# A change to a kernel

A Trainium2 kernel in raw Bass for eight cores. Each change is traced through the code before it is run; then its result is given, and at the end why.

## The inputs

From the reference program:

~~~python
kernel_name = 'mk_seq_postln_d2_jaxref_r4_9bd314'
~~~

The reference program's inputs, by name, type and shape, before any split over the cores:

~~~text
L0_attn_x: float32 [16, 512, 256]
L0_attn_w_qkv: float32 [256, 3072]
L0_attn_w_out: float32 [1024, 256]
L0_ffn_theta: float32 [256, 256]
L0_ffn_phi: float32 [256, 256]
L0_ffn_theta_noise: float32 [256, 256]
L0_ffn_phi_noise: float32 [256, 256]
L1_attn_wq: float32 [256, 256]
L1_attn_wk: float32 [256, 256]
L1_attn_wv: float32 [256, 256]
L1_attn_wgq: float32 [256, 128]
L1_attn_wgk: float32 [256, 128]
L1_attn_wgv: float32 [256, 128]
L1_attn_r_out_w: float32 [128, 256]
L1_attn_gate_local_w: float32 [16, 16]
L1_attn_gate_remote_w: float32 [16, 16]
L1_attn_w_out: float32 [256, 256]
L1_ffn_w_gate: float32 [704, 256]
L1_ffn_w_up: float32 [704, 256]
L1_ffn_w_down: float32 [256, 704]
~~~

## The kernel

This version passes the check below. Parts that the changes do not touch are left out, as marked.

~~~python
from contextlib import ExitStack
import numpy as np
from concourse import mybir
FP32 = mybir.dt.float32
FP32R = mybir.dt.float32r
BF16 = mybir.dt.bfloat16
ACT = mybir.ActivationFunctionType
ALU = mybir.AluOpType
AX = mybir.AxisListType
P = 128
D = 256
DC = D // P
W = 64
SEQ = 512
GT = 256
GROUPS = SEQ // GT
TILES = GT // P
BLOCKS = GT // W
QUAD = 4
HEADS = 16
PAIRS = HEADS // 2
NEG = -3.0e38
MASK_STEPS = 12
EPS = 1e-5
class At:
    def __init__(self, n):
        self.n = n
        self.g = n % GROUPS
        self.b = n % 2
    def after(self, per, k):
        return self.n * per + k
    def next(self):
        return At(self.n + 1)
    def prev(self):
        return At(self.n - 1)
def split_product(nc, out, terms, first=True, last=True):
    for n, ((lh, ll), (rh, rl)) in enumerate(terms):
        nc.tensor.matmul(out, lh, rh, start=(first and n == 0), stop=False)
# ... lines 39 to 44 stand in the diff
def wait_alone(engine, semaphore, value, passed):
    engine.wait_ge(semaphore, value)
    engine.sem_inc(passed, 1)
def ahead(at, j, k, end):
    if j + k < BLOCKS:
        return at, j + k
    return None if end else (at.next(), j + k - BLOCKS)
def behind(at, j, k):
    if j >= k:
        return at, j - k
    return None if at.n == 0 else (at.prev(), j - k + BLOCKS)
def tile_behind(at, j, k):
    block = behind(at, j, k)
    return (block[0], block[1] // 2) if block and block[1] % 2 else None
def block(stage, k, *args):
    def run(at, j, end):
        of = ahead(at, j, k, end) if k >= 0 else behind(at, j, -k)
        if of:
            stage(*of, *args)
    return run
def tile(stage, k):
    def run(at, j, end):
        of = tile_behind(at, j, -k)
        if of:
            stage(*of)
    return run
def group(stage, k, *args):
    def run(at, j, end):
        if k == 0:
            stage(at, *args)
        elif not end:
            stage(at.next(), *args)
    return run
def only(n, stage, *args):
    def run(at, j, end):
        if at.n == n:
            stage(*args)
    return run
def emit_blocks(groups, schedule):
    for n in range(groups):
        for j in range(BLOCKS):
            for run in schedule[j]:
                run(At(n), j, n == groups - 1)
def emit_steps(stages, count, first, last):
    for i in range(first, last + 1):
        for stage, k in stages:
            if 0 <= i + k < count:
                stage(At(i + k))
class Weights:
    pass
def build_identity(nc, ident):
    zeroed = nc.alloc_semaphore("ident_zeroed")
    with nc.Block() as block:
        @block.gpsimd
        def _(pool):
            nc.gpsimd.memset(ident[:], 0.0).then_inc(zeroed, 1)
            pool.wait_ge(zeroed, 1)
            nc.gpsimd.affine_select(ident[:], ident[:], pattern=[[-1, P]], compare_op=ALU.not_equal,
                                    fill=1.0, base=0, channel_multiplier=1)
# ... lines 104 to 110 left out
        for kind, at, own in ((0, 0, True), (1, W, True), (2, 0, True), (0, W, False), (1, 0, False)):
# ... lines 112 to 128 left out
def key_window(KT, c, g, j, rows=slice(0, P)):
    own = (g * BLOCKS + j) * W
    if (g, j) == (0, 0):
        return KT[rows, c, 0:2 * W]
    if j % 2:
        return KT[rows, c, own - W:own + W]
    both = KT[rows, c, own - W:own + W].rearrange("p (b k) -> p b k", b=2)
    return both[:, ::-1, :]
def half(h):
    return slice(h * W, (h + 1) * W)
def phase_attention0(nc, ident, X, x, masks, w_qkv, w_out, region, overlay, others, phases, ffn):
    DH = 64
    INNER = HEADS * DH
    IC = INNER // P
    assert IC == PAIRS
    GROUPS_ALL = len(X)
    BLOCKS_ALL = GROUPS_ALL * BLOCKS
    x_v = x.rearrange("(n t p) d -> n p t d", t=TILES, p=P)
    with ExitStack() as ctx:
        def sb(name, shape, dt=FP32, at=ctx):
            return at.enter_context(nc.sbuf_tensor("a_" + name, shape, dt))
        def bank(name):
            return ctx.enter_context(nc.psum_tensor("a_" + name, [P, 512], FP32))
        def sem(name):
            return nc.alloc_semaphore("a_" + name)
        Wq, Wo = region.projections, region.output
        with ExitStack() as early:
            staged = [sb(f"staged{i}", [P, DC, INNER], at=early) for i in range(3)]
            staged_o = sb("staged_o", [P, IC, D], at=early)
        AO = [sb("att_h", [P, IC, P], FP32R), sb("att_l", [P, IC, P], FP32R)]
        E = [[sb(f"probs{b}{k}", [P, QUAD, 2 * W]) for k in range(2)] for b in range(2)]
        Sm = [sb(f"scores{k}", [P, QUAD, 2 * W]) for k in range(2)]
        PT = [sb(f"probsT{k}", [P, QUAD, 2 * W]) for k in range(2)]
        QT = [sb(f"q{g}", [P, PAIRS, GT]) for g in (1, 0)][::-1]
        Vs = sb("v_shifted", [P, GROUPS * TILES, INNER])
        mhalf = sb("minus_half", [P, 1])
        xT = [sb("xT_h", [P, DC, GT], FP32R), sb("xT_l", [P, DC, GT], FP32R)]
        KT = sb("kT", [P, IC, SEQ])
        Va = sb("v", [P, GROUPS * TILES, INNER])
        negmax = sb("negmax", [P, 2, QUAD])
        sums = sb("sums", [P, 2, 2, QUAD])
        inv = sb("inv", [P, 2, 2, QUAD])
        stats = sb("stats", [P, 6])
        mv = sb("mean_var", [P, 2])
        rstd = sb("rstd", [P, 2])
        PIECES = [(i, first * INNER // 4, last * INNER // 4)
                  for i, first, last in ((0, 0, 1), (0, 1, 2), (0, 2, 4), (1, 0, 2), (1, 2, 4), (2, 0, 2), (2, 2, 4))]
        parts = [tuple(w[:, :, first:last] for w in (staged[i], Wq[i][0], Wq[i][1])) for i, first, last in PIECES]
        O_PARTS = len(parts)
        parts += [tuple(w[:, half * IC // 2:(half + 1) * IC // 2, :] for w in (staged_o, Wo[0], Wo[1])) for half in range(2)]
        w_v = w_qkv.rearrange("(c p) n -> p c n", p=P)
        o_v = w_out.rearrange("(c p) n -> p c n", p=P)
        sources = [w_v[:, :, i * INNER + first:i * INNER + last] for i, first, last in PIECES]
        sources += [o_v[:, half * IC // 2:(half + 1) * IC // 2, :] for half in range(2)]
        def pieces_used(kind, n):
            i = "qkv".index(kind)
            end = (n % 2 + 1) * INNER // 2 if kind == "v" else (n + 1) * INNER // 4
            return next(k + 1 for k, (of, first, last) in enumerate(PIECES) if of == i and end <= last)
        scoreB = [bank(f"score{k}") for k in range(2)]
        transB = [bank(f"trans{k}") for k in range(2)]
        fillB = [bank(f"fill{k}") for k in range(2)]
# ... lines 190 to 195 stand in the diff
        free = QT[0][:].rearrange("p c t -> p (c t)")
        squares = [free[:, t * 2 * D:(t + 1) * 2 * D] for t in range(TILES)]
        sq_sum = [free[:, 2 * TILES * D + n * TILES * D:2 * TILES * D + (n + 1) * TILES * D].rearrange("p (t d) -> p t d", t=TILES) for n in PHASED]
        FFN_DVE = {(0, 0, 0): (phases.angles,), (0, 0, 1): (phases.turns_off, 0), (0, 1, 0): (phases.turns_off, 1),
                   (0, 1, 1): (phases.turns_off, 2), (0, 2, 0): (phases.within_half_turn,), (0, 3, 0): (ffn.scales, 0),
                   (1, 0, 0): (ffn.scales, 1), (1, 0, 1): (ffn.rounds, 0, 0), (1, 1, 0): (ffn.rounds, 0, 1),
                   (1, 2, 0): (ffn.rounds, 0, 2), (1, 3, 0): (ffn.rounds, 0, 3), (2, 0, 0): (ffn.scales, 2),
                   (2, 0, 1): (ffn.rounds, 1, 0), (2, 1, 0): (ffn.rounds, 1, 1), (2, 2, 0): (ffn.rounds, 1, 2),
                   (2, 2, 1): (phases.lows,), (2, 3, 0): (ffn.rounds, 1, 3), (3, 0, 1): (ffn.rounds, 2, 0), (3, 1, 0): (ffn.rounds, 2, 1),
                   (3, 2, 1): (phases.residual, At(0), sq_sum[0])}
        FFN_POOL = {(0, 3): (ffn.over_scale, 0), (1, 1): (ffn.over_scale, 1), (2, 1): (ffn.times_scale, 0),
                    (2, 3): (ffn.over_scale, 2), (3, 0): (ffn.times_scale, 1)}
        FFN_ACT = {(1, 0): (0, 0), (1, 2): (0, 1), (2, 0): (1, 0), (2, 2): (1, 1), (3, 0): (2, 0), (3, 2): (2, 1)}
        def mixed_heads(k):
            return resB[k][:, 0:MIXED].rearrange("p (u q) -> p u q", u=QUAD)
        x_loaded = [sem(f"x_loaded{n}") for n in range(GROUPS_ALL)]
        w_loaded = [sem(f"w_loaded{i}") for i in range(len(parts))]
        w_high, w_low = sem("w_high"), sem("w_low")
        mask_step = sem("mask_step")
        xT_done = sem("xT_done")
        xh_done = sem("xh_done")
        xl_done = sem("xl_done")
        q_proj, k_proj, v_proj = sem("q_proj"), sem("k_proj"), sem("v_proj")
        q_out = sem("q_out")
        k_out, v_out = sem("k_out"), sem("v_out")
        vs_top, vs_bottom = sem("vs_top"), sem("vs_bottom")
        scored = sem("scored")
        masked = sem("masked")
        expd = sem("expd")
        inverted = sem("inverted")
        normed = sem("normed")
        transposed = sem("transposed")
        pT_out = sem("pT_out")
        mixed = sem("mixed")
        ah_out = sem("ah_out")
        al_out = sem("al_out")
        projected = sem("projected")
        added = sem("added")
        stated = sem("stated")
        aggregated = sem("aggregated")
        stats_seen = sem("stats_seen")
        varied = sem("varied")
        rooted = sem("rooted")
        finished = sem("finished")
        phases.noise, phases.turns = [Va[:, TILES + i, :].rearrange("p (c n) -> p c n", c=DC) for i in range(2)]
        FIRST, LAST = At(0), At(GROUPS_ALL - 1)
        FILL = [[("x", 0)], [("q", 0), ("q", 1), ("q", 2)], [("q", 3), ("k", 0)], [("k", 1), ("k", 2)],
                [("k", 3)], [("v", 0), ("v", 1)], [("v", 2)], [("v", 3)]]
        ORDER = [job for jobs in FILL for job in jobs]
        EVACUATED = {"x": (xl_done, 1), "q": (q_out, 4), "k": (k_out, 4), "v": (v_out, 4)}
        def fill_bank(at, kind, n):
            return fillB[(at.g * len(ORDER) + ORDER.index((kind, n))) % 2]
        with nc.Block() as block:
            @block.sync
            def _(sp):
                def shift(at):
                    t0 = at.g * TILES
                    sp.wait_ge(v_out, at.after(4, 4))
                    wait_earlier(sp, mixed, at.after(8, -8))
# ... lines 255 to 260 left out
                for i, (to, _, _) in enumerate(parts):
# ... lines 262 to 275 left out
            def _(pool):
# ... lines 277 to 292 left out
                for n in range(GROUPS_ALL):
                    for j in range(BLOCKS):
# ... lines 295 to 311 left out
            def _(act):
# ... lines 313 to 342 left out
                def body():
                    for n in range(GROUPS_ALL):
                        at, g = At(n), n % GROUPS
                        end = n == LAST.n
                        for j in range(BLOCKS):
                            after = ahead(at, j, 1, end)
                            if after:
                                exps(*after, 0)
                            if end and j in PHASE_BLOCK:
# ... lines 352 to 361 left out
                            if not end:
# ... lines 363 to 372 left out
                            if not end:
                                for job in FILL[2 * j + 1]:
                                    fill(at.next(), *job)
                                if n == 0 and j == BLOCKS - 1:
                                    phases.sines(act)
                                if n == LAST.n - 1 and j == BLOCKS - 2:
                                    act.wait_ge(q_proj, 4 * GROUPS_ALL)
                                    phases.highs(act)
                            else:
# ... lines 382 to 387 left out
                                if j == BLOCKS - 2:
# ... lines 389 to 393 left out
            def _(dve):
                def maximum(at, j, k, first=False):
                    dve.wait_ge(scored, at.after(8, 2 * j + k + 1))
                    if not first:
                        dve.wait_ge(expd, at.after(8, 2 * j + k - 1))
                    masked_lowest(nc, Sm[k], negmax[:, k, :], scoreB[k], masks, at.g, j).then_inc(masked, 1)
# ... lines 400 to 428 left out
                for k in range(2):
                    maximum(FIRST, 0, k, first=True)
# ... lines 431 to 453 left out
                def body():
                    for n in range(GROUPS_ALL):
                        at, g = At(n), n % GROUPS
                        end = n == LAST.n
                        for j in range(BLOCKS):
                            t = j // 2
                            if n == 0 and j == 1:
                                others.vector(dve)
                            if not end:
                                for job in FILL[2 * j]:
                                    fill(at.next(), *job)
                            elif j in PHASE_BLOCK:
                                m = At(PHASE_BLOCK[j])
                                phases.low(dve, m, phase_bank[m.n, 0], xT)
                            for k in range(2):
                                after = ahead(at, j, 1, end)
                                if after:
                                    inverse(*after, k)
                                after = ahead(at, j, 2, end)
                                if after:
                                    maximum(*after, k)
                            before = tile_behind(at, j, 1)
                            if before:
                                statistics(*before)
                            for k in range(2):
                                dve.wait_ge(ah_out, at.after(8, 2 * j + k + 1))
                                cols = slice((j % 2) * W, (j % 2) * W + W)
                                nc.vector.tensor_tensor(AO[1][:, 4 * k:4 * k + 4, cols], mixed_heads(k),
                                                        AO[0][:, 4 * k:4 * k + 4, cols].bitcast(FP32),
                                                        ALU.subtract).then_inc(al_out, 1)
                            if n == LAST.n and j == BLOCKS - 1:
                                phases.residual(dve, At(1), sq_sum[1])
                            if not end:
                                for job in FILL[2 * j + 1]:
                                    fill(at.next(), *job)
                            elif j in PHASE_BLOCK:
                                m = At(PHASE_BLOCK[j])
                                for u in range(TILES):
                                    phases.sums(dve, m, u, squares, sq_sum[m.n])
                            ffn_work(n, j, 0)
                            if j % 2:
                                dve.wait_ge(projected, at.after(2, t + 1))
                                nc.vector.tensor_tensor(X[n][:, t, :], outB, X[n][:, t, :], ALU.add).then_inc(added, 1)
                            if before:
                                normalise(*before)
                            ffn_work(n, j, 1)
                body()
            @block.tensor
            def _(pe):
                def fill(at, kind, n, first=False):
                    b = fill_bank(at, kind, n)
                    i = ORDER.index((kind, n))
                    if i >= 2:
                        before, m = ORDER[i - 2]
                        freed, per = EVACUATED[before]
                        pe.wait_ge(freed, at.after(per, m + 1))
                    elif not first:
                        before, m = ORDER[i - 2]
# ... lines 512 to 523 stand in the diff
                    if first and i:
                        pe.wait_ge(w_low, pieces_used(kind, n))
                    if kind in "qk":
                        for h in range(2):
                            f = (2 * n + h) * P
                            last = split_product(nc, b[:, h * GT:(h + 1) * GT],
                                                 [([w[:, c, f:f + P] for w in Wq["qk".index(kind)]], [v[:, c, :] for v in xT])
                                                  for c in range(DC)])
                        last.then_inc(q_proj if kind == "q" else k_proj, 1)
                    if kind == "v":
                        t, half = divmod(n, 2)
                        f = half * 512
                        split_product(nc, b[:], [([v[:, c, t * P:(t + 1) * P] for v in xT],
                                                  [w[:, c, f:f + 512] for w in Wq[2]]) for c in range(DC)]).then_inc(v_proj, 1)
                def scores(at, j, first=False):
                    if j == 0:
                        pe.wait_ge(q_out, at.after(4, 4))
                        pe.wait_ge(k_out, at.after(4, 4))
                    if not first:
                        pe.wait_ge(masked, at.after(8, 2 * j))
                    for u in range(QUAD):
                        for k in range(2):
                            c = QUAD * k + u
                            for h in range(2):
                                last = nc.tensor.matmul(scoreB[k][half(h ^ k), u * P:(u + 1) * P],
                                                        QT[at.g][half(h), c, j * W:(j + 1) * W],
                                                        key_window(KT, c, at.g, j, half(h)), start=True, stop=True)
                            if u == QUAD - 1:
                                last.then_inc(scored, 1)
                for kind, n in ORDER:
                    if (kind, n) == ("v", 0):
                        scores(FIRST, 0, first=True)
                    fill(FIRST, kind, n, first=True)
                scores(FIRST, 1)
                def body():
                    for n in range(GROUPS_ALL):
                        at, g = At(n), n % GROUPS
                        end = n == LAST.n
# ... lines 562 to 567 stand in the diff
                                ins.then_inc(transposed, 1)
                            if not end:
                                for job in FILL[2 * j]:
                                    fill(at.next(), *job)
                            elif j in PHASE_BLOCK:
                                m = At(PHASE_BLOCK[j])
                                if m.n == 0:
                                    pe.wait_ge(v_out, 4 * GROUPS_ALL)
                                else:
                                    pe.wait_ge(phases.squared, m.after(TILES, -1))
                                phases.transposes(pe, m, phase_bank[m.n, 0])
                            after = ahead(at, j, 2, end)
# ... lines 580 to 585 stand in the diff
                            values = (Va if j % 2 else Vs)[:, g * TILES + t, :]
                            for k in range(2):
                                pe.wait_ge(pT_out, at.after(8, 2 * j + k + 1))
                                wait_earlier(pe, al_out, at.after(8, 2 * j + k - 1))
                                if j % 2 == 0 and k == 0:
                                    wait_earlier(pe, added, at.after(2, t))
                                for u in range(QUAD):
                                    c = QUAD * k + u
                                    for h in range(2):
                                        head = slice(h * W, (h + 1) * W)
                                        ins = nc.tensor.matmul(resB[k][head, u * W:(u + 1) * W],
                                                               values[:, c * P + h * W:c * P + (h + 1) * W],
                                                               PT[k][:, u, half(h ^ k)], start=True, stop=True)
                                ins.then_inc(mixed, 1)
                            if not end:
                                for job in FILL[2 * j + 1]:
                                    fill(at.next(), *job)
                            elif j in PHASE_BLOCK:
                                m = At(PHASE_BLOCK[j])
                                wait_earlier(pe, phases.squared, m.after(TILES, 0))
                                for u in range(TILES):
                                    phases.product(pe, m, u, phase_bank[m.n, 1 + u], xT)
                            if j % 2:
# ... lines 609 to 614 stand in the diff
                                                         for c in range(k * QUAD, (k + 1) * QUAD)], first=k == 0, last=k == 1)
                                ins.then_inc(projected, 1)
                body()
def phases_layer(nc, keep, ident, X, theta, phi, theta_noise, phi_noise):
    def sb(name, shape, dt=FP32):
        return keep.enter_context(nc.sbuf_tensor("b_" + name, shape, dt))
    def sem(name):
        return nc.alloc_semaphore("b_" + name)
    layer = Weights()
    stats, mv = [[sb(f"{name}{b}", [P, TILES, n]) for b in range(2)] for name, n in (("stats", 6), ("mean_var", 2))]
    rstd, offset = [[sb(f"{name}{b}", [P, TILES]) for b in range(2)] for name in ("rstd", "offset")]
    mhalf, mone = sb("minus_half", [P, TILES]), sb("minus_one", [P, TILES])
    loaded, step, sined = sem("angles_loaded"), sem("angle_step"), sem("sined")
    weights_low = sem("weights_low")
    xT_done, multiplied = sem("xT_done"), sem("multiplied")
    xh_done, squared, sized, finished = sem("xh_done"), sem("squared"), sem("sized"), sem("finished")
    xl_done, summed, added, stated = sem("xl_done"), sem("summed"), sem("added"), sem("stated")
    aggregated, varied = sem("aggregated"), sem("varied")
    stats_seen = sem("stats_seen")
    set_up, root_step, rooted = sem("set_up"), sem("root_step"), sem("rooted")
    angle = layer.angle = sb("angle", [P, DC, 2 * D])
    def weights(region):
        layer.parts = [region.enter_context(nc.sbuf_tensor(f"b_w_{part}", [P, DC, 2 * D], FP32R)) for part in "hl"]
    def sync(sp):
        for to, half, src in ((layer.angle, 0, theta), (layer.angle, 1, phi), (layer.noise, 0, theta_noise), (layer.noise, 1, phi_noise)):
            sp.dma_start(to[:, :, half * D:(half + 1) * D],
                         src.rearrange("(c p) n -> p c n", p=P)).then_inc(loaded, 16)
    C1 = 6.28125
    C2 = float(np.float32(np.float16(2 * np.pi - C1)))
    C3 = float(2 * np.pi - C1 - C2)
    ROUND = 1.5 * 2.0 ** 23
    def angles(dve):
        angle, noise, turns = layer.angle, layer.noise, layer.turns
        dve.wait_ge(loaded, 64)
        nc.vector.tensor_tensor(angle[:], angle[:], noise[:], ALU.add).then_inc(step, 1)
        dve.wait_ge(step, 1)
        nc.vector.tensor_scalar(turns[:, :, 0:D], angle[:, :, 0:D], 1 / (2 * np.pi), 0.25, ALU.mult, ALU.add)
        nc.vector.tensor_scalar(turns[:, :, D:2 * D], angle[:, :, D:2 * D], 1 / (2 * np.pi), None, ALU.mult).then_inc(step, 1)
        dve.wait_ge(step, 2)
        nc.vector.tensor_scalar(turns[:], turns[:], ROUND, ROUND, ALU.add, ALU.subtract).then_inc(step, 1)
    def turns_off(dve, i):
        dve.wait_ge(step, 3 + i)
        nc.vector.scalar_tensor_tensor(layer.angle[:], layer.turns[:], -(C1, C2, C3)[i], layer.angle[:],
                                       ALU.mult, ALU.add).then_inc(step, 1)
    def within_half_turn(dve):
        angle = layer.angle
        dve.wait_ge(step, 6)
        nc.vector.tensor_scalar(angle[:, :, 0:D], angle[:, :, 0:D], np.pi / 2, None, ALU.add).then_inc(step, 1)
        dve.wait_ge(step, 7)
        nc.vector.tensor_scalar(angle[:], angle[:], 3.1415925, -3.1415925, ALU.min, ALU.max).then_inc(step, 1)
    def sines(act):
        act.wait_ge(step, 8)
        nc.scalar.activation(layer.angle[:], layer.angle[:], ACT.Sin).then_inc(sined, 1)
    def highs(act):
        act.wait_ge(sined, 1)
        nc.scalar.copy(layer.parts[0][:], layer.angle[:]).then_inc(sined, 1)
    def lows(dve):
        dve.wait_ge(sined, 2)
        nc.vector.tensor_tensor(layer.parts[1][:], layer.angle[:], layer.parts[0][:].bitcast(FP32),
                                ALU.subtract).then_inc(weights_low, 1)
    def transposes(pe, at, bank):
        for t in range(TILES):
            for c in range(DC):
                last = nc.tensor.transpose(bank[:, c * GT + t * P:c * GT + t * P + P], X[at.n][:, t, c * P:(c + 1) * P], ident[:])
        last.then_inc(xT_done, 1)
    def high(act, at, bank, xT, again=False):
# ... lines 681 to 748 left out
def attention1_constants(nc, keep):
# ... lines 750 to 764 left out
    def late(region):
        weights.head_v = region.enter_context(nc.sbuf_tensor("c_head_v", [P, LP, CH, DH1], FP32))
        weights.latent_masks = region.enter_context(nc.sbuf_tensor("c_lat_masks", [P, GROUPS * TILES, LAT], FP32))
        weights.pooled_xT = region.enter_context(nc.sbuf_tensor("c_pooled_xT", [P, DC, 2, LAT], FP32))
    def lay_gates(region):
        weights.gates = region.enter_context(nc.sbuf_tensor("c_w_gates", [P, 2, DC, CH, DH1], FP32))
# ... lines 771 to 814 left out
def attention1_weights(nc, constants, wq, wk, wv, wgq, wgk, wgv, r_out_w, gate_local_w, gate_remote_w, w_out):
# ... lines 816 to 820 left out
    def projections(region):
        weights.projections = [region.enter_context(nc.sbuf_tensor(f"c_w_{part}", [P, DC, NW], FP32R)) for part in "hl"]
    def output(region):
        weights.output = [region.enter_context(nc.sbuf_tensor(f"c_wout_{part}", [P, DC, D], FP32R)) for part in "hl"]
    def used_as_loaded(region):
        weights.latent = region.enter_context(nc.sbuf_tensor("c_w_latent", [P, DC, 2 * P], FP32))
        weights.remote = region.enter_context(nc.sbuf_tensor("c_w_remote", [P, D], FP32))
    def staging(region):
        weights.staged = region.enter_context(nc.sbuf_tensor("c_stage", [P, DC, NW], FP32))
        weights.staged_o = region.enter_context(nc.sbuf_tensor("c_stage_o", [P, DC, D], FP32))
    def sync(sp):
        chunks = "(c p) n -> p c n"
        for src, at in ((wq, 0), (wk, D), (wv, 2 * D), (wgq, 3 * D)):
# ... lines 834 to 858 left out
def phase_attention1(nc, ident, X, masks, w, split, phases, ffn, inputs):
    GROUPS_ALL = len(X)
    GL = GT // POOLED
    with ExitStack() as ctx:
# ... lines 863 to 896 left out
        E = [[sb(f"probs{b}{k}", [P, QUAD, 2 * W]) for k in range(2)] for b in range(BLOCKS)]
        negmax = sb("negmax", [P, 2, QUAD])
        sums = sb("sums", [P, BLOCKS, 2, QUAD])
        inv = sb("inv", [P, BLOCKS, 2, QUAD])
# ... lines 901 to 906 left out
        scoreB = [bank(f"score{k}") for k in range(2)]
# ... lines 908 to 917 left out
        COUNT = {kind: sum(k == kind for k, _ in ORDER) for kind, _ in ORDER}
# ... lines 919 to 947 left out
        al_out = sem("al_out")
# ... lines 949 to 956 left out
        FIRST, LAST = At(0), At(GROUPS_ALL - 1)
# ... lines 958 to 971 left out
        sq_sum = [E[BLOCKS - 1][k][:].rearrange("p u k -> p (u k)").rearrange("p (t d) -> p t d", t=TILES) for k in range(2)]
# ... lines 973 to 975 left out
        with nc.Block() as engines:
            @engines.sync
            def _(sp):
# ... lines 979 to 989 left out
            def _(pool):
# ... lines 991 to 1044 left out
            def _(act):
# ... lines 1046 to 1106 left out
                def after_first(stage):
                    return lambda at, j, end: stage(at, j, end) if at.n else None
                def weight_jobs(last):
                    def run(at, j, end):
                        if end == last:
# ... lines 1112 to 1128 left out
                for k in range(2):
                    probs_out(LAST, BLOCKS - 1, k)
# ... lines 1131 to 1137 left out
            def _(dve):
                def mask_scores(at, j, k, first=False):
                    dve.wait_ge(scored, at.after(8, 2 * j + k + 1))
                    if not first:
                        dve.wait_ge(expd, at.after(8, 2 * j + k - 1))
                    masked_lowest(nc, Sm[k], negmax[:, k, :], scoreB[k], masks, at.g, j).then_inc(masked, 1)
# ... lines 1144 to 1207 left out
                def attention_low(at, t):
                    dve.wait_ge(ah_out, at.after(2, t + 1))
                    nc.vector.tensor_tensor(AO[1][:], gated[2][:], AO[0][:].bitcast(FP32), ALU.subtract).then_inc(al_out, 1)
# ... lines 1211 to 1249 left out
                for k in range(2):
                    mask_scores(FIRST, 0, k, first=True)
# ... lines 1252 to 1261 left out
                def weight_lows(last):
                    def run(at, j, end):
                        if end == last:
# ... lines 1265 to 1274 left out
                def input_scales():
                    def run(at, j, end):
# ... lines 1277 to 1318 left out
            def _(pe):
# ... lines 1320 to 1322 left out
                def fill(at, kind, n):
# ... lines 1324 to 1338 left out
                    if kind == "x":
                        if at.n:
                            pe.wait_ge(phases.finished, at.n + 1)
                        for t in range(TILES):
                            for c in range(DC):
                                last = nc.tensor.transpose(b[:, c * GT + t * P:c * GT + t * P + P],
                                                           X[at.n][:, t, c * P:(c + 1) * P], ident[:])
                    if kind == "q":
                        pe.wait_ge(xl_done, at.after(1, 1))
                    if kind in "qk":
                        for c in range(DC):
                            last = project(b[:, c * GT:(c + 1) * GT], (0 if kind == "q" else D) + c * P)
                    if kind == "v":
                        for t in range(TILES):
                            last = split_product(nc, b[:, t * D:(t + 1) * D],
                                                 [([v[:, c, t * P:(t + 1) * P] for v in xT],
                                                   [w[:, c, 2 * D:3 * D] for w in Wp]) for c in range(DC)])
                    if kind == "l":
                        pe.wait_ge(pooled, at.after(2, 2))
                        project(b[:, 0:GT], 3 * D)
                        for c in range(DC):
                            nc.tensor.matmul(b[:, GT:GT + LAT], Wg[:, c, 0:P], xpT[:, c, 0, :], start=(c == 0), stop=(c == DC - 1))
                        for c in range(DC):
                            last = nc.tensor.matmul(b[:, GT + LAT:GT + LAT + P], xpT[:, c].rearrange("p a l -> p (a l)"),
                                                    Wg[:, c, P:2 * P], start=(c == 0), stop=(c == DC - 1))
                    if kind == "g":
                        pe.wait_ge(q_out, at.after(1, 1))
                        for c in range(DC):
                            last = nc.tensor.matmul(b[:, c * GT:(c + 1) * GT], gates[:, n, c].rearrange("p h d -> p (h d)"),
                                                    QT[:, c, :], start=True, stop=True)
                    if kind == "s":
                        pe.wait_ge(gkv_out, at.after(1, 1))
                        last = nc.tensor.matmul(b[:], GQ[:, n * P:(n + 1) * P], GK[:].rearrange("p h l -> p (h l)"),
                                                start=True, stop=True)
                    if kind == "t":
                        pe.wait_ge(lnormed, at.after(2, n + 1))
                        pairs = lE[n][:].rearrange("p (u a) l -> p u (a l)", a=2)
                        for u in range(LP):
                            last = nc.tensor.transpose(b[:, u * P:(u + 1) * P], pairs[:, u, :], ident[:])
                    if kind == "m":
                        pe.wait_ge(lPT_out, at.after(2, 2))
                        for u in range(LP):
                            last = nc.tensor.matmul(b[:, 0:GT], GV[:, u, :], lPT[:, u, :], start=(u == 0), stop=(u == LP - 1))
                    if kind == "r":
                        pe.wait_ge(rT_out, at.after(1, 1))
                        for c in range(DC):
                            last = nc.tensor.matmul(b[:, c * GT:(c + 1) * GT], Wr[:, c * P:(c + 1) * P], RT[:],
                                                    start=True, stop=True)
                    last.then_inc(filled[kind], 1)
                def scores(at, j, first=False):
                    if j % 2 == 0:
                        pe.wait_ge(q_spread, at.after(4, j + 2))
                    if j == 0:
                        pe.wait_ge(k_out, at.after(1, 1))
                    if not first:
                        pe.wait_ge(masked, at.after(8, 2 * j))
                    for u in range(QUAD):
                        c, pair = divmod(u, 2)
                        for k in range(2):
                            for h in range(2):
                                last = nc.tensor.matmul(scoreB[k][half(h), u * P:(u + 1) * P],
                                                        Qh[at.b][half(k), c, 2 * pair + h, j * W:(j + 1) * W],
                                                        key_window(KT, c, at.g, j, half(k)), start=True, stop=True)
                            if u == QUAD - 1:
                                last.then_inc(scored, 1)
                def project_tile(at, t):
# ... lines 1405 to 1417 stand in the diff
                scores(FIRST, 1)
                for n in LATE:
                    for t in range(TILES):
                        phases.product(pe, At(n), t, late_bank[n, 1 + t], late_xT[n % 2])
                for job in FIRST_ORDER[9:]:
                    fill(FIRST, *job)
                def transposes(at, j):
                    for k in range(2):
                        pe.wait_ge(normed, at.after(8, 2 * j + k + 1))
                        for u in range(QUAD):
                            ins = nc.tensor.transpose(transB[k][:, u * P:(u + 1) * P], E[j][k][:, u, :], ident[:])
                        ins.then_inc(transposed, 1)
                def mix_values(at, j):
                    if j == 0:
                        pe.wait_ge(v_out, at.after(1, 1))
                        for shifted in v_shift:
                            pe.wait_ge(shifted, at.after(16, 16))
                    if j % 2 == 0:
                        wait_earlier(pe, added, at.after(2, j // 2 - 1))
                    values = Va if j % 2 else Vs
                    out = mixed_tile(at.n, j // 2)
                    pe.wait_ge(pT_out, at.after(8, 2 * j + 2))
                    for c in range(DC):
                        for parity in range(2):
                            for u in range(QUAD):
                                k, pair = divmod(u, 2)
                                rows = slice(u * 2 * DH1, (u + 1) * 2 * DH1)
                                ins = nc.tensor.matmul(out[rows, c, (j % 2) * W:(j % 2 + 1) * W],
                                                       values[parity][:, at.g * TILES + j // 2, c * P + rows.start:c * P + rows.stop],
                                                       PT[k][:, 2 * c + pair, half(parity)],
                                                       start=(parity == 0), stop=(parity == 1))
                    ins.then_inc(mixed, 1)
                def weight_jobs(last):
                    def run(at, j, end):
                        if end == last:
                            for m in range(W_JOBS):
                                fill(at.next(), "w", m)
                    return run
                emit_blocks(GROUPS_ALL, [
                    [block(transposes, -1), group(fill, 1, "x", 0), block(scores, 2), group(fill, 1, "q", 0),
                     group(fill, 1, "l", 0), block(mix_values, -1)],
                    [block(transposes, -1), group(fill, 1, "s", 0), group(fill, 1, "s", 1), block(scores, 2),
                     group(fill, 1, "k", 0), group(fill, 1, "g", 0), block(mix_values, -1), tile(project_tile, -2)],
                    [block(transposes, -1), group(fill, 1, "v", 0), group(fill, 1, "g", 1), block(mix_values, -1),
                     block(scores, 2), group(fill, 1, "t", 0), group(fill, 1, "t", 1), weight_jobs(True)],
                    [block(transposes, -1), group(fill, 1, "m", 0), block(scores, 2), group(fill, 1, "r", 0),
                     block(mix_values, -1), only(LAST.n, transposes, LAST, BLOCKS - 1), tile(project_tile, -2),
                     weight_jobs(False)],
                ])
                mix_values(LAST, BLOCKS - 1)
                for m in EARLY:
                    fill(At(GROUPS_ALL), "f", m)
                project_tile(LAST, TILES - 1)
                pe.wait_ge(masked, LAST.after(8, 8))
                pe.wait_ge(pT_out, LAST.after(8, 8))
                for part in range(2):
                    inputs.gate_up(pe, At(0), part)
BLK = 16
HALF_STEP = 1.5 * 2.0 ** 22
# ... lines 1477 to 1482 left out
def ffn_weights(nc, keep, ident, w_gate, w_up, w_down):
# ... lines 1484 to 1511 left out
    def rest(keep):
        weights.down = keep.enter_context(nc.sbuf_tensor("d_w2", [P, FC, D], FP32))
# ... lines 1514 to 1573 left out
    def transposes(pe, i, bank):
        part, tiles = weights.jobs[i][0:2]
        pe.wait_ge(quantised, part + 1)
        for t, src in enumerate(tiles):
            ins = nc.tensor.transpose(bank[:, t * P:(t + 1) * P], src, ident[:])
        ins.then_inc(turned, 1)
    def high(act, i, bank):
        _, _, n, h, _ = weights.jobs[i]
        act.wait_ge(turned, i + 1)
        nc.scalar.copy(h, bank[:, 0:n]).then_inc(highed, 1)
    def low(dve, i, bank):
        _, _, n, h, l = weights.jobs[i]
# ... lines 1586 to 1599 left out
def ffn_inputs(nc, keep, early, ident, x, w):
# ... lines 1601 to 1665 left out
    def transposes(pe, at, bank):
        pe.wait_ge(quantised, at.after(1, 1))
        for c in range(DC):
            ins = nc.tensor.transpose(bank[:, c * P:(c + 1) * P], xq[at.n % QUANTISED][:, c * P:(c + 1) * P], ident[:])
# ... lines 1670 to 1696 left out
def phase_fp4_ffn(nc, ident, x, w, inputs, y, y_stored):
# ... lines 1698 to 1705 left out
    with ExitStack() as ctx:
# ... lines 1707 to 1749 left out
        LAST = TILES_ALL - 1
# ... lines 1751 to 1754 left out
        with nc.Block() as block:
            @block.sync
            def _(sp):
# ... lines 1758 to 1762 left out
            def _(pe):
# ... lines 1764 to 1771 left out
                def h_transposes(at):
                    pe.wait_ge(hquant, at.after(1, 1))
                    wait_earlier(pe, hT_out, at.after(1, 0))
                    for c in range(FC):
                        ins = nc.tensor.transpose(hB[:, c // 3, (c % 3) * P:(c % 3 + 1) * P],
                                                  hq[at.b][:, c * P:(c + 1) * P], ident[:])
# ... lines 1778 to 1788 left out
            def _(act):
# ... lines 1790 to 1809 left out
            def _(pool):
# ... lines 1811 to 1833 left out
            def _(dve):
# ... lines 1835 to 1894 left out
def build_program(nc, L0_attn_x, L0_attn_w_qkv, L0_attn_w_out, L0_ffn_theta, L0_ffn_phi, L0_ffn_theta_noise,
# ... lines 1896 to 1901 left out
    INNER = L0_attn_w_out.shape[0]
    with ExitStack() as keep:
        def sb(name, shape, dt=FP32, at=keep):
            return at.enter_context(nc.sbuf_tensor(name, shape, dt))
        ident = sb("ident", [P, P])
# ... lines 1907 to 1909 left out
        phases = phases_layer(nc, keep, ident, X, L0_ffn_theta, L0_ffn_phi, L0_ffn_theta_noise, L0_ffn_phi_noise)
        split = attention1_weights(nc, constants, L1_attn_wq, L1_attn_wk, L1_attn_wv, L1_attn_wgq, L1_attn_wgk,
                                   L1_attn_wgv, L1_attn_r_out_w, L1_attn_gate_local_w, L1_attn_gate_remote_w, L1_attn_w_out)
        ffn = ffn_weights(nc, keep, ident, L1_ffn_w_gate, L1_ffn_w_up, L1_ffn_w_down)
        PROJECTION = 2 * DC * INNER
        first = Weights()
        with ExitStack() as region:
            first.projections = [[sb(f"a_w{name}_{part}", [P, DC, INNER], FP32R, region) for part in "hl"] for name in "qkv"]
            first.output = [sb(f"a_wout_{part}", [P, INNER // P, D], FP32R, region) for part in "hl"]
# ... lines 1919 to 1935 left out
        with ExitStack() as region:
            sb("region", [P, 3 * PROJECTION + 2 * INNER // P * D], at=region)
            build_identity(nc, ident)
            with nc.cleanup_on_exit():
                phase_attention0(nc, ident, X, x, masks, L0_attn_w_qkv, L0_attn_w_out, first, split, constants, phases, ffn)
            ffn.rest(region)
            with ExitStack() as early:
                inputs = ffn_inputs(nc, region, early, ident, X, ffn)
            with nc.cleanup_on_exit():
                phase_attention1(nc, ident, X, masks, constants, split, phases, ffn, inputs)
            sb("inputs_kept", [P, inputs.SIZE], at=region)
            phase_fp4_ffn(nc, ident, X, ffn, inputs, out.rearrange("b n d -> (b n) d"), out_stored)
# ... lines 1948 to 1964 left out
~~~

## The check

Each version is built for the chip and then run in the instruction-level simulator with its race detector on. The run must end, and the outputs must be finite and agree with the reference within bounds. A version can fail by a data race, a semaphore race, a deadlock, NaN or inf, wrong values, a read of memory that it has not written, or a refusal by the build. The simulator fills memory that was never written with NaN and refuses most reads of bytes that still belong to an earlier tile. The race detector takes semaphore waits and drains, with what follows from them, as order. Queue order serves between TensorE's matmuls and transposes, except in the row-tile case below; on another engine it does not order a compute instruction's write after an earlier compute instruction's read, whatever the distance. It also counts as data races, when nothing orders them, two engines on one PSUM bank and 32-partition quadrant, reads included; two matmuls from different row tiles of one tiling mode into one bank and quadrant; and two Pool instructions in which different Q7 cores both read or both write the same 16 partitions, the cores being counted from each operand's start partition. A wait on an engine's compute instruction covers its earlier compute instructions. Most reads of SBUF or PSUM bytes last written under another tensor's name are refused, padding included.

## Change 1, to the kernel above

~~~diff
--- before.py
+++ after.py
@@ -39,6 +39,10 @@
         nc.tensor.matmul(out, lh, rl, start=False, stop=False)
         ins = nc.tensor.matmul(out, ll, rh, start=False, stop=(last and n == len(terms) - 1))
     return ins
+def keep_busy(nc, out, ident, count):
+    plain = ident[:].bitcast(BF16)
+    for _ in range(count):
+        nc.tensor.matmul(out, plain[:, 0:P], plain, start=True, stop=True)
 def wait_earlier(engine, semaphore, value):
     if not isinstance(value, int) or value > 0:
         engine.wait_ge(semaphore, value)
@@ -190,6 +194,8 @@
         resB = [bank(f"res{k}") for k in range(2)]
         MIXED = QUAD * W
         outB = resB[0][:, MIXED:MIXED + D]
+        spare = scoreB[0][:, 0:2 * P]
+        IDLE = [45, 8, 20, 8]
         PHASED = range(2)
         PHASE_BLOCK = {0: 0, 1: 1}
         phase_bank = {(n, i): fillB[(n * 3 + i) % 2] for n in PHASED for i in range(3)}
@@ -512,12 +518,16 @@
                         freed, per = EVACUATED[before]
                         pe.wait_ge(freed, at.after(per, m + 1 - per))
                     if kind == "x":
+                        if first:
+                            keep_busy(nc, spare, ident, 16)
                         pe.wait_ge(x_loaded[at.n], 16)
                         for t in range(TILES):
                             for c in range(DC):
                                 last = nc.tensor.transpose(b[:, c * GT + t * P:c * GT + t * P + P],
                                                            X[at.n][:, t, c * P:(c + 1) * P], ident[:])
                         last.then_inc(xT_done, 1)
+                        if first:
+                            keep_busy(nc, spare, ident, 14)
                         return
                     if i == 1:
                         pe.wait_ge(xl_done, at.after(1, 1))
@@ -562,6 +572,8 @@
                         for j in range(BLOCKS):
                             t = j // 2
                             for k in range(2):
+                                if end and j == BLOCKS - 1:
+                                    keep_busy(nc, spare, ident, 8)
                                 pe.wait_ge(normed, at.after(8, 2 * j + k + 1))
                                 for u in range(QUAD):
                                     ins = nc.tensor.transpose(transB[k][:, u * P:(u + 1) * P], E[j % 2][k][:, u, :], ident[:])
@@ -580,6 +592,8 @@
                             if after:
                                 scores(*after)
                             if j == 0:
+                                wait_earlier(pe, al_out, at.after(8, 0))
+                                keep_busy(nc, resB[1][:, MIXED:MIXED + 2 * P], ident, IDLE[n])
                                 pe.wait_ge(v_out, at.after(4, 4))
                                 pe.wait_ge(vs_top, at.after(16, 16))
                                 pe.wait_ge(vs_bottom, at.after(16, 16))
@@ -609,6 +623,8 @@
                                 if n == 0 and t == 0:
                                     pe.wait_ge(w_low, len(parts))
                                 for k in range(2):
+                                    if end and j == BLOCKS - 1:
+                                        keep_busy(nc, spare, ident, 14)
                                     pe.wait_ge(al_out, at.after(8, 2 * j + k + 1))
                                     ins = split_product(nc, outB,
                                                         [([a[:, c, :] for a in AO], [w[:, c, :] for w in Wo])
@@ -1405,13 +1421,17 @@
                     pe.wait_ge(al_out, at.after(2, t + 1))
                     split_product(nc, projected_tile(at.n, t), [([a[:, c, :] for a in AO], [w[:, c, :] for w in Wo])
                                                       for c in range(DC)]).then_inc(projected, 1)
+                spare = scoreB[1][:, 0:2 * P]
+                keep_busy(nc, spare, ident, 6)
                 for job in FIRST_ORDER[0:3]:
                     fill(FIRST, *job)
+                    keep_busy(nc, spare, ident, 8)
                 pe.wait_ge(before_finished, 1)
                 for n in LATE:
                     phases.transposes(pe, At(n), late_bank[n, 0])
                 for job in FIRST_ORDER[3:7]:
                     fill(FIRST, *job)
+                    keep_busy(nc, spare, ident, 8)
                 scores(FIRST, 0, first=True)
                 for job in FIRST_ORDER[7:9]:
                     fill(FIRST, *job)
~~~

### Trace

1. Hunks, in order.
   - `keep_busy`: `count` matmuls from `ident` viewed as bf16, each with `start=True, stop=True` and no semaphore.
   - Phase 0 names: `spare = scoreB[0][:, 0:2 * P]` and `IDLE` with four entries.
   - Phase 0 `fill`, kind "x", when `first`: 16 dummies before the `x_loaded` wait and 14 after the transposes, into scoreB[0].
   - Phase 0 last block: 8 dummies before each `normed` wait, into scoreB[0].
   - Phase 0, j == 0: a wait on `al_out` for 8n, then IDLE[n] dummies into resB[1] columns 256 to 511.
   - Phase 0 last projection: 14 dummies per k into scoreB[0].
   - Phase 1 start: `spare = scoreB[1][:, 0:2 * P]`, 6 dummies, then 8 after each of the first seven fills.

2. Operand legality. `ident` is [128, 128] fp32, 512 bytes per partition, so its bf16 view is [128, 256]. Stationary `plain[:, 0:P]` is 128 by 128, moving is 128 by 256, and output is 256 fp32 columns, 1 KiB. Columns 0 to 255 and 256 to 511 each sit within one 2 KiB bank. Both operands are SBUF and bf16, and the output is fp32 PSUM. 1.0 in fp32 splits into bf16 halves 0 and 1.0, so every product is finite. The width-changing `bitcast` is not shown elsewhere; the shapes fit if the last axis is rescaled, and nothing printed speaks against that.

3. Is `ident` written before the first dummy, which now precedes `pe.wait_ge(x_loaded[at.n], 16)`? `build_identity` has its own `with nc.Block()` before phase 0. The old first transposes waited only for x and also read `ident[:]`, with no identity semaphore, so the block boundary has to carry that order. The dummies read the same bytes under the same name.

4. First x fill, scoreB[0]. Who else uses the bank by then? `scores(FIRST, 0, first=True)` comes when `(kind, n) == ("v", 0)`, after x, q and k. DVE reads the bank only after `dve.wait_ge(scored, ...)`. The score matmuls use `start=True`, so old data and bits do not matter. Their K is 64 (`QT[at.g][half(h), ...]`), a row tile, while the dummies use all 128 rows. The wait on `q_out` 4 follows `q_proj` increments issued after the dummies, which orders the two by semaphore also.

5. The j == 0 dummies, with n running 0 to 3. `FFN_DVE` has keys up to n = 3 and places `phases.residual` for the first group there, and `IDLE` has four entries. The length of X is in a left-out part; the schedule keys point to four groups, so the index fits.

6. Could the new wait hang? At n = 1 it asks `al_out` >= 8. In the previous group at j = 3, the projection loop with k = 1 already ran `pe.wait_ge(al_out, at.after(8, 2 * j + k + 1))`, which is 0 + 6 + 1 + 1 = 8. At n = 3 the value 24 was met in the same way. The wait is redundant and adds no cycle.

7. Does a dummy in resB[1] collide with a reader of that bank? Readers are `mixed_heads(1)` on the engine that raises `ah_out` and on DVE. `al_out` = 8n is the increment for block 3, k = 1 of the previous group, and DVE issued that instruction after `dve.wait_ge(ah_out, ...)` for the same pair. Both readers are therefore finished. At n = 0 no mixing has yet been issued, so there is no reader of mixed values. `added` reads `outB`, which is in resB[0].

8. What does `start=True` do to resB[1]'s columns 0 to 255? The Trainium skill's PSUM page states that it clears the written-bits over the whole bank and the quadrants written, not the data. All mixing matmuls there are `start=True, stop=True`, and no group is open across the dummies. The old heads are already consumed by step 7, so this closes.

9. Last block, n = 3, j = 3: dummies in scoreB[0] before the `normed` waits. Has DVE finished `maximum(LAST, 3, 0)`, the last read of this bank? DVE runs `maximum(*after, k)` with ahead 2 at j = 1, before its `al_out` instructions of j = 1. PE at j = 1 projects after waiting `al_out` 24 + 2 + 0 + 1 = 27, then 28. Those increments come after both `maximum` calls in DVE's program, and a wait on an engine's compute instruction covers its earlier compute instructions. At j = 2 and 3, `ahead(at, j, 2, end)` is None, so no new scores exist to be overwritten. ACT's exponentials sit behind `masked_lowest`, which outputs `Sm[k]` in SBUF.

10. The last projection: 14 dummies between the k = 0 and k = 1 halves of an open group in `outB`. Would that clear the group's bits? `outB` is resB[0] and the dummies go to scoreB[0], another bank. Bits are cleared only in the bank of the output, so the k = 1 half still accumulates.

11. Phase 1 start. The six dummies come before any fill. Could phase 0 still be using the physical bank? The first "x" fill at n = 0 also writes PSUM with no wait printed for `at.n == 0`, after phase 0's engine block, so readers of phase 0 are behind the same boundary.

12. Is scoreB[1] also a fill bank or `late_bank` during the first seven jobs? The assignments are in left-out lines. `scores(FIRST, 0, first=True)` follows the last dummies at once and writes scoreB[0] and scoreB[1] without a `masked` wait; its only visible waits are `q_spread` and `k_out`. That makes a live tenant there unlikely, since its reader would have to be covered by those two waits or by an earlier wait of PE, but it does not prove it.

13. Dummy then score in scoreB[1] with only queue order between them: the dummy spans all rows in the 128-row mode, and the score uses rows 64 to 127 in a 64-row mode. The fault counted is two different row tiles of one tiling mode, and these are of two modes with overlapping rows. Scores overwrite with `start=True`, and `scored` fires on a later score matmul, so DVE cannot meet a dummy.

14. Weighing. No semaphore increment is added, the one added wait is already met, and no data is overwritten that a visible reader still needs. The riskiest printed access is the last-block write into scoreB[0], closed by the j = 1 `al_out` wait for 28. Remaining doubt lies in the hidden phase 1 bank assignment and the bf16 view. The forecast is a pass.

Verdict before the run: it passes the check (chance of passing: 84 in 100).

### Result

The version passed the check. It also gave the right result on a Trainium2 chip.

## Why change 1 passed

A near version failed with a data race:

~~~text
PsumBankConflict: PSUM bank conflict (core 0): Activation READ(a_res1) and the earlier PE WRITE(a_res1) both use PSUM bank 7, partitions 0-31, and nothing orders them: the earlier instruction is PE instruction #1443 and engine Activation is only synchronized with PE instructions through #1423.
Prior Instruction I-3011 :  PE Matmult out=[dt.float32@a_res1_set+256:[[512, 128], [1, 256]]] in=[dt.bfloat16@ident_set:[[256, 128], [1, 256]], dt.bfloat16@ident_set:[[256, 128], [1, 128]]] start_tensor_calc=True stop_tensor_calc=True tile_size=(128, 128) tile_position=(0, 0) 
[cut]
~~~

From that version to this one:

~~~diff
--- before.py
+++ after.py
@@ -195,5 +195,5 @@
         MIXED = QUAD * W
         outB = resB[0][:, MIXED:MIXED + D]
-        spare = resB[1][:, MIXED:MIXED + 2 * P]
+        spare = scoreB[0][:, 0:2 * P]
         IDLE = [45, 8, 20, 8]
         PHASED = range(2)
@@ -593,5 +593,6 @@
                                 scores(*after)
                             if j == 0:
-                                keep_busy(nc, spare, ident, IDLE[n])
+                                wait_earlier(pe, al_out, at.after(8, 0))
+                                keep_busy(nc, resB[1][:, MIXED:MIXED + 2 * P], ident, IDLE[n])
                                 pe.wait_ge(v_out, at.after(4, 4))
                                 pe.wait_ge(vs_top, at.after(16, 16))
~~~

The easiest place to break is the last group's last block, where dummies run before `pe.wait_ge(normed, ...)` and before the `al_out` wait of the projection. ACT may then still be reading the mixed heads in resB[1].

This version sends those dummies to `spare = scoreB[0][:, 0:2 * P]`. That bank's last reader is DVE's `maximum` for block 3, issued in block 1 ahead of the `al_out` instructions. The block 1 projection on PE waits `al_out` up to 28, so the reads are over.

In the near version `spare` was `resB[1][:, MIXED:MIXED + 2 * P]`. The message reports a PE write at `a_res1_set+256` and an Activation read of `a_res1`, with ACT synchronized only through PE #1423. The pair is likely in the last block: after block 2's final mixing matmul come 8 dummies, 4 transposes and 8 dummies, which is 20, and 1443 - 1423 = 20. The site is inferred, since the message gives no block.

The deciding rule comes from the PSUM skill page and the message: two engines on one bank and quadrant collide even at disjoint columns, so columns 256 to 511 do not protect a reader of columns 0 to 255.

At j == 0 the resB[1] dummies are safe: for n of 1 or more the preceding projection already waited `al_out` 8n, and at n = 0 no mixing has been issued yet.

The trace in hindsight. The forecast was right. Steps 7 and 9 decided it: step 9 recounts as 24 + 2 + 0 + 1 = 27, then 28, and both come after both block 3 `maximum` calls. Step 6 recounts too: 0 + 6 + 1 + 1 = 8, and 24 at n = 3, so the added wait is already met.



Steps 5 and 12 leaned on left-out lines: the group count and the `late_bank` assignment. The pass settles for the checker that the bf16 view builds, that `IDLE` has enough entries, and that scoreB[1] has no live tenant at the start of phase 1. The chip run gave the right result.

To carry over. When filler matmuls are added to a PSUM bank, check every other engine's reads of that whole bank and quadrant at each place the filler is issued, not only its columns, and name the wait that ends the last read.
